# A change to a kernel

A Trainium2 kernel in Tile. Each change is traced through the code before it is run; then its result is given, and at the end why.

## The inputs

From the reference program:

~~~python
kernel_name = 'mk_prb_d1_jaxref_r8_b4c78d'
_drawn_inputs = setup_inputs
def setup_inputs(seed: int=0):
    np.random.seed(seed)
    _w = jnp.asarray
    def _L0_attn_setup():
        import jax, jax.numpy as jnp
        import numpy as np
        B, S, HID = (2, 256, 512)
        H, P, N, G, K = (128, 64, 128, 8, 4)
        INTER = H * P
        CONV_DIM = INTER + 2 * G * N
        CHUNK = 128
        EPS = 1e-05
        DT_MIN, DT_MAX = (0.0, 100.0)
        def _segsum(a):
            c = a.shape[-1]
            s = jnp.cumsum(a, axis=-1)
            diff = s[..., :, None] - s[..., None, :]
            mask = jnp.tril(jnp.ones((c, c), dtype=bool))
            return jnp.where(mask, diff, -jnp.inf)
        key = jax.random.key(seed)
        ks = jax.random.split(key, 4)
        proj = INTER + CONV_DIM + H
        return {'x': jax.random.normal(ks[0], (B, S, HID), jnp.float32), 'in_proj_w': jax.random.normal(ks[1], (proj, HID), jnp.float32) * 0.02, 'conv_w': jax.random.normal(ks[2], (CONV_DIM, 1, K), jnp.float32) * 0.2, 'conv_b': jnp.zeros((CONV_DIM,), jnp.float32), 'dt_bias': jnp.ones((H,), jnp.float32), 'A_log': jnp.log(jnp.arange(1, H + 1, dtype=jnp.float32)), 'D': jnp.ones((H,), jnp.float32), 'norm_w': jnp.ones((INTER,), jnp.float32), 'out_proj_w': jax.random.normal(ks[3], (HID, INTER), jnp.float32) * 0.02}
    _L0_attn_in = _L0_attn_setup()
    def _L0_ffn_setup():
        import jax, jax.numpy as jnp
        import numpy as np
        R = 16
        ALPHA = 32
        SCALING = ALPHA / R
        E = 8
        TOP_K = 2
        key = jax.random.key(seed)
        ks = jax.random.split(key, 5)
        B, S, D = (4, 256, 512)
        x = jax.random.normal(ks[0], (B, S, D), dtype=jnp.float32)
        base_W = jax.random.normal(ks[1], (D, D), dtype=jnp.float32) * 0.02
        router_W = jax.random.normal(ks[2], (E, D), dtype=jnp.float32) * 0.02
        lora_A = jax.random.normal(ks[3], (E, D, R), dtype=jnp.float32) * 0.02
        lora_B = jax.random.normal(ks[4], (E, R, D), dtype=jnp.float32) * 0.02
        return {'x': x, 'base_W': base_W, 'router_W': router_W, 'lora_A': lora_A, 'lora_B': lora_B}
    _L0_ffn_in = _L0_ffn_setup()
    _d = {'L0_attn_x': _L0_attn_in['x'], 'L0_attn_in_proj_w': _L0_attn_in['in_proj_w'], 'L0_attn_conv_w': _L0_attn_in['conv_w'], 'L0_attn_conv_b': _L0_attn_in['conv_b'], 'L0_attn_dt_bias': _L0_attn_in['dt_bias'], 'L0_attn_A_log': _L0_attn_in['A_log'], 'L0_attn_D': _L0_attn_in['D'], 'L0_attn_norm_w': _L0_attn_in['norm_w'], 'L0_attn_out_proj_w': _L0_attn_in['out_proj_w'], 'L0_ffn_base_W': _L0_ffn_in['base_W'], 'L0_ffn_router_W': _L0_ffn_in['router_W'], 'L0_ffn_lora_A': _L0_ffn_in['lora_A'], 'L0_ffn_lora_B': _L0_ffn_in['lora_B']}
    _x0 = _d['L0_attn_x']
    _d['L0_attn_x'] = jax.random.normal(jax.random.fold_in(jax.random.key(seed), 1), (1, 1024, 512), dtype=_x0.dtype)
    del _x0
    return _d
def setup_inputs(seed=0):
    import zlib
    import numpy as np
    out = dict(_drawn_inputs(seed))
    spreads = {'L0_attn_conv_b': (0.0, 0.1),
     'L0_attn_dt_bias': (1.0, 0.6),
     'L0_attn_D': (1.0, 0.2),
     'L0_attn_norm_w': (1.0, 0.2)}
    factors = {'L0_attn_A_log': 8.0, 'L0_ffn_router_W': 2.736}
    for name, (base, spread) in spreads.items():
        noise = np.random.default_rng([zlib.crc32(name.encode()), seed]).standard_normal(out[name].shape)
        drawn = base * np.exp(spread * noise) if base else spread * noise
        out[name] = jnp.asarray(drawn.astype(out[name].dtype))
    for name, factor in factors.items():
        out[name] = (out[name] * factor).astype(out[name].dtype)
    return out
~~~

## The kernel

This version passes the check below. Parts that the changes do not touch are left out, as marked.

~~~python
from contextlib import ExitStack
import concourse.bass as bass
import concourse.tile as tile
from concourse import mybir
from concourse.masks import make_identity
from concourse._compat import with_exitstack
F32 = mybir.dt.float32
FR = mybir.dt.float32r
AF = mybir.ActivationFunctionType
ALU = mybir.AluOpType
AX = mybir.AxisListType
PSUM = bass.MemoryType.PSUM
DRAM = bass.MemoryType.DRAM
P = 128
S = 1024
HID = 512
NK = HID // P
NZ = S // P
H = 128
NB = 64
NU = NB // 2
G = 8
BPG = NB // G
HALF = 512
EPS = 1e-5
E = 8
R = 16
LOG1P = (0.9999999952868719, -0.49999902417180064, 0.33329962268053415, -0.2495413213634476,
         0.19675931467275276, -0.1530557012774992, 0.10603616887810988, -0.056959159243310784,
         0.01985126271217153, -0.003243980880759148)
ALL = -1
ENGINES = ("PE", "ACT", "DVE", "POOL", "SP")
LAG = {(a, b): lag for a, row in dict(PE=(0.0, 0.17, 0.21, 0.2, 0.2), ACT=(0.17, 0.12, 0.12, 0.17, 0.17),
                                      DVE=(0.16, 0.1, 0.125, 0.16, 0.11), POOL=(0.1, 0.08, 0.15, 0.06, 0.02),
                                      SP=(0.05, 0.05, 0.05, 0.05, 0.0)).items() for b, lag in zip(ENGINES, row)}
FREE = 0.17
SWITCH = 1.3
SHORT, LONG, HALVES, MIDDLE = range(4)
TURN = ((0.0, 0.06, 0.145, 0.05), (0.0, 0.0, 0.145, 0.0), (0.19, 0.26, 0.0, 0.15), (0.0, 0.05, 0.145, 0.0))
URGE = dict(w=9.24, part=-0.279, proj=-0.002, evac=-1.876, silu=-2.632, group=-0.486, hT=0.407, xdt=2.385, xf=-1.176,
            split=-0.323, ps=-2.368, st=-1.089, Ll=-7.231, Lr=6.458, Le=2.863, Lm=5.964, el=-2.393, yo=0.086,
            tt=-1.918, y=3.42, yt=-3.901, out=1.039, switch=2.019, short=0.042, long=0.133, halves=-1.335,
            middle=-3.841, leave=2.869, c0=36.517, c=0.019, ffn=32.348, rt=-5.457, la=-0.436, early=-6.249,
            hold=0.232, gate=-0.092, w0=79.012)
CAPS = dict(hs=5, gate=15, ct=2, L=7, e=2, xdt=25, wr=3, wh=3, wl=8, y=4, tt=2, xf=2, mm=13, ts=3, yy=17)
class Buf:
    def __init__(self, kind, name, shape=None, dt=F32):
        self.kind, self.name, self.shape, self.dt = kind, name, shape, dt
        self.slot, self.past, self.left, self.order, self.tile, self.used = None, [], 0, None, None, 0.0
    def __call__(self):
        return self.tile
    def make(self):
        pool = self.kind.pool
        tag = f"{pool.name}{self.slot}"
        self.tile = pool.space.tile(self.shape or [P, pool.elems], self.dt, tag=tag, name=self.name, bufs=1)
class Kind:
    def __init__(self, pool, cap, fifo=True, late=False):
        self.pool, self.cap, self.fifo, self.late = pool, cap, fifo, late
        self.made, self.given, self.live = 0, 0, 0
        pool.kinds.append(self)
class Pool:
    def __init__(self, name, n, elems, space):
        self.name, self.elems, self.space, self.kinds = name, elems, space, []
        self.free = [(0.0, i) for i in range(n)]
    def spare(self):
        return len(self.free) - sum(min(k.cap - k.live, k.made - k.given) for k in self.kinds if not k.late)
class Op:
    __slots__ = ("eng", "dur", "fn", "urge", "deps", "takes", "frees", "port", "table", "lag", "mode", "n", "waits",
                 "after", "ready", "start")
class Plan:
    def __init__(self):
        self.ops = []
    def buf(self, kind, name, *spec):
        b = Buf(kind, name, *spec)
        if kind:
            b.order = kind.made
            kind.made += 1
        return b
    def op(self, eng, dur, fn, r=(), w=(), urge=0.0, take=(), port=False, table=None, lag=None,
           mode=SHORT):
        o = Op()
        o.eng, o.dur, o.fn, o.urge, o.port, o.table, o.lag, o.mode = eng, dur, fn, round(urge, 6), port, table, lag, mode
        o.n, o.deps, o.takes, o.frees = len(self.ops), {}, [], []
        seen = set()
        for refs, write in ((r, False), (w, True), (take, None)):
            for ref in refs:
                b, mask = ref if isinstance(ref, tuple) else (ref, ALL)
                if b not in seen:
                    seen.add(b)
                    b.left += 1
                    o.frees.append(b)
                if write is None:
                    b.past.append((0, o, True))
                    continue
                for m, p, wrote in b.past:
                    if m & mask and (write or wrote) and p is not o:
                        o.deps[p.n] = p
                b.past.append((mask, o, write))
        self.ops.append(o)
        return o
    def run(self):
        for o in self.ops:
            o.waits, o.after, o.ready = len(o.deps), [], 0.0
        for o in self.ops:
            for d in o.deps.values():
                d.after.append(o)
        todo = {e: [] for e in ENGINES}
        until = dict.fromkeys(ENGINES, 0.0)
        for o in self.ops:
            if not o.waits:
                todo[o.eng].append(o)
        port, table, mode, t, order, left = 0.0, None, SHORT, 0.0, [], len(self.ops)
        while left:
            began = False
            soon = 1e30
            for e in ENGINES:
                if until[e] > t + 1e-9:
                    soon = min(soon, until[e])
                    continue
                best, stay = None, False
                for o in todo[e]:
                    same = e == "PE" and o.mode == mode == HALVES
                    if o.ready > t + 1e-9:
                        soon = min(soon, o.ready)
                        stay |= same and o.ready < t + URGE["hold"]
                        continue
                    urge = o.urge
                    if o.table and o.table != table:
                        urge += URGE["switch"]
                    if e == "PE" and o.mode != mode:
                        urge += URGE[("short", "long", "halves", "middle")[o.mode]]
                        if mode == HALVES:
                            urge += URGE["leave"]
                    if best is not None and (best_urge, best.n) <= (urge, o.n):
                        continue
                    if o.port and port > t + 1e-9:
                        soon = min(soon, port)
                        continue
                    wanted = {}
                    for b in o.frees:
                        if b.kind and b.slot is None:
                            wanted.setdefault(b.kind, []).append(b)
                    good, many = True, {}
                    for k, bs in wanted.items():
                        pool = k.pool
                        many[pool] = many.get(pool, 0) + len(bs)
                        if k.live + len(bs) > k.cap or (k.fifo and bs[0].order != k.given):
                            good = False
                            break
                        if k.late and pool.spare() < many[pool]:
                            good = False
                            break
                        ready = sorted(f[0] for f in pool.free)
                        if len(ready) < many[pool]:
                            good = False
                            break
                        if ready[many[pool] - 1] > t + 1e-9:
                            soon = min(soon, ready[many[pool] - 1])
                            stay |= same and ready[many[pool] - 1] < t + URGE["hold"]
                            good = False
                            break
                    if good:
                        best, best_urge = o, urge
                if best is None or stay and best.mode != mode:
                    continue
                o = best
                todo[e].remove(o)
                o.takes = [b for b in o.frees if b.kind and b.slot is None]
                for b in o.takes:
                    k = b.kind
                    k.pool.free.sort()
# ... lines 172 to 174 left out
                dur = o.dur
                if o.table and o.table != table:
                    dur += SWITCH
                    table = o.table
                if e == "PE":
                    dur += TURN[mode][o.mode]
                    mode = o.mode
                o.start = t
                until[e] = t + dur
# ... lines 184 to 188 left out
                soon = min(soon, until[e])
                done = t + (o.lag if o.lag is not None else dur + FREE)
                for b in o.frees:
                    b.left -= 1
# ... lines 193 to 209 left out
def block_kernel(ctx, tc, x, in_w, conv_w, conv_b, dt_bias, A_log, Dv, norm_w, out_w,
                 base_w, router_w, lora_a, lora_b, out):
    nc = tc.nc
    act, dve, pool, pe, sp = nc.scalar, nc.vector, nc.gpsimd, nc.tensor, nc.sync
    const = ctx.enter_context(tc.tile_pool(name="const", bufs=1))
    dram = ctx.enter_context(tc.tile_pool(name="dram", bufs=1, space=DRAM))
    sb = ctx.enter_context(tc.tile_pool(name="sb", bufs=1))
    psum = ctx.enter_context(tc.tile_pool(name="psum", bufs=1, space=PSUM))
    ctx.enter_context(tc.manual_schedule())
    def ctile(shape, name, dt=F32):
        return const.tile(shape, dt, tag=name, name=name)
# ... lines 221 to 229 left out
    cb = ctile([P, 80], "cb")
    nw = ctile([P, NB], "nw")
    dtb = ctile([P, 1], "dtb")
    negA = ctile([P, 1], "negA")
    Dt = ctile([P, NB], "Dt")
    acum_d = dram.tile([H, S], F32, name="acum_d")
    exp_d = dram.tile([H, S], F32, name="exp_d")
    elast_d = dram.tile([H, NZ], F32, name="elast_d")
    g_d = [dram.tile([BPG, P, S], F32, name=f"g_d{g}") for g in range(G)]
    pl = Plan()
    op = pl.op
    xpool = Pool("x", 2, 4096, sb)
    big, wide, small = Pool("big", 30, 1024, sb), Pool("wide", 3, 1792, sb), Pool("small", 15, 512, sb)
    K = {n: Kind(big, CAPS.get(n, 1)) for n in ("hs", "gate", "bT", "ct", "cbm", "bh", "bl", "L", "e", "xdt", "dts", "As",
                                                "dec", "eA")}
    K |= {n: Kind(big, c, late=True) for n, c in dict(ow=8, gr=3, gh=3, gl=3, wb=4, ff=3).items()}
    K |= {n: Kind(xpool, 1) for n in ("xh", "xl")}
    K["ow2"] = Kind(xpool, 2, late=True)
    K |= {n: Kind(wide, 1) for n in ("xdh", "xdl", "st")}
    K |= {n: Kind(small, CAPS[n]) for n in ("wr", "wh", "wl", "y", "tt", "xf")}
    K |= {n: Kind(small, c, late=True) for n, c in dict(acc=8, sq=2, ow_r=4, moe=1, lb=1).items()}
    banks = Pool("banks", 8, HALF, psum)
    K |= {n: Kind(banks, CAPS[n], fifo=False) for n in ("mm", "ts", "yy")}
    for n, k in K.items():
        k.name = n
    def new(kind, name, inner=None, dt=F32, shape=None):
        if inner:
            shape = [P, K[kind].pool.elems // inner, inner]
        return pl.buf(K[kind], name, shape, dt)
    def thing(name):
        return pl.buf(None, name)
    def halves(h):
        return slice(h * HALF, (h + 1) * HALF)
    def zsl(z):
        return slice(z * P, (z + 1) * P)
    def f32(a):
        return a.bitcast(F32)
    def zmask(half):
        return 15 << 4 * half
    CONST, ACUM_D, EXP_D = (thing(n) for n in ("const", "acum_d", "exp_d"))
    XH, XL = new("xh", "xh", S, FR), new("xl", "xl", S, FR)
    G_D = [thing(f"g_d{g}") for g in range(G)]
    def dma(dst, src, lag, **kw):
        return op("SP", 0.45, lambda: sp.dma_start(dst(), src()), lag=lag, **kw)
    def split(raw, hi, lo, urge, dur=(0.53, 1.24)):
        op("ACT", dur[0], lambda: act.activation(hi(), raw(), AF.Copy), r=[raw], w=[hi], take=[lo], urge=urge)
        op("POOL", dur[1], lambda: pool.tensor_tensor(lo(), raw(), f32(hi()), ALU.subtract), r=[raw, hi], w=[lo],
           urge=urge, port=True)
    warm = new("mm", "warm")
    def warm_up(n):
        def go():
            for _ in range(n):
                pe.matmul(warm()[:, :P], ident, ident, start=True, stop=True)
        return go
    op("PE", 6.0, warm_up(12), w=[warm], urge=-9.0)
    wdt, w0 = [[new(k, f"{k}_{n}", P, d) for k, d in (("wr", F32), ("wh", FR), ("wl", FR))] for n in ("dt", "0")]
    root = ctile([P, 1], "root")
    op("ACT", 0.2, lambda: act.activation(root, eps_t, AF.Sqrt), urge=-9.0, table="sqrt")
    norm = ctile([P, 80], "norm")
    xts = [new("hs", f"x{j}", HID) for j in range(4)]
    for n, what in enumerate((0, 1, wdt, 2, 3, w0, 4, 5, 6, 7)):
        lag, urge = 2.64 + (0.3, 0.38)[n > 2] * n + 0.1 * (n > 2), -8.0 + 0.001 * n
        if what in (wdt, w0):
            dma(what[0], lambda row=144 if what is wdt else 0: in_w[row], lag, w=[what[0]], urge=urge)
        else:
            j, i = divmod(what, 2)
            dma(lambda j=j, i=i: xts[j]()[:, i, :], lambda z=what: x[zsl(z), :], lag, w=[(xts[j], 1 << i)], urge=urge)
    def load(*pairs):
        def go():
            for a, b in pairs:
                sp.dma_start(a, b)
        return go
    op("SP", 1.0, load((dtb, dt_bias), (negA, A_log)), w=[(CONST, 1)], urge=-7.9, lag=5.0)
    op("SP", 3.5, load((cw, conv_w), (cb, conv_b), (nw, norm_w), *(
        (Dt[64 * j:64 * j + 64, :], Dv[j:j + 1, :].partition_broadcast(64)) for j in range(2))), w=[(CONST, 2)],
       urge=2.5, lag=6.0)
    split(*wdt, -7.3)
    split(*w0, -6.85)
    for j in range(4):
        xt = xts[j]
        mv, rs, nm, bst = (norm[:, 20 * j + a:20 * j + b] for a, b in ((0, 4), (4, 6), (6, 8), (8, 20)))
        sc, xn = thing(f"scale{j}"), new("L", f"xn{j}", HID)
        ur = -7.0 + 0.01 * j
        def stats(i, xt=xt, mv=mv, bst=bst):
            def go():
                dve.bn_stats(bst[:, 6 * i:6 * i + 6], xt()[:, i, :])
                dve.bn_aggr(mv[:, 2 * i:2 * i + 2], bst[:, 6 * i:6 * i + 6])
            return go
        def scales(mv=mv, rs=rs, nm=nm):
            dve.reciprocal(rs, rs)
            dve.scalar_tensor_tensor(nm, mv[:, 0:4:2], -1.0, rs, ALU.mult, ALU.mult)
# ... lines 321 to 331 left out
        for i in range(2):
            z = 2 * j + i
            tp = new("ts" if i else "yy", f"xT{z}", P)
            def turn(tp=tp, xn=xn, i=i):
                for k in range(NK):
                    pe.transpose(tp()[:, k, :], xn()[:, i, zsl(k)], ident)
            op("PE", 0.436, turn, r=[(xn, 1 << i)], w=[tp], urge=ur)
            op("ACT", 0.48, lambda tp=tp, z=z: act.activation(XH()[:, :, zsl(z)], tp(), AF.Copy), r=[tp],
               w=[(XH, 1 << z)], urge=ur, take=[XL])
            op("DVE", 0.6, lambda tp=tp, z=z: dve.tensor_tensor(XL()[:, :, zsl(z)], tp(), f32(XH()[:, :, zsl(z)]),
                                                                ALU.subtract),
               r=[tp, (XH, 1 << z)], w=[(XL, 1 << z)], urge=ur)
        if j == 0:
            op("PE", 1.4, warm_up(6), r=[xn], w=[warm], urge=-6.995)
    def project(w, acc, half, urge, take=(), quarters=False):
        for q in range(2) if quarters else ():
            def go(q=q):
                n, c = 0, slice(q * 256, q * 256 + 256)
                hi, lo = w[0](), w[1]()
                for a, b in ((hi, XH()), (hi, XL()), (lo, XH())):
                    for k in range(NK):
                        pe.matmul(acc()[:, c], a[:, k, :], b[:, k, halves(half)][:, c], start=n == 0, stop=n == 11)
                        n += 1
            mk = 3 << 4 * half + 2 * q
            op("PE", 1.44, go, r=[w[0], w[1], (XH, mk), (XL, mk)], w=[(acc, 1 << q)], urge=urge,
               take=take if q == 0 else (), mode=LONG)
        for q in () if quarters else range(2):
            def go(q=q):
                n = 6 * q
                hi, lo = w[0](), w[1]()
                for k in (2 * q, 2 * q + 1):
                    for a, b in ((hi, XH()), (hi, XL()), (lo, XH())):
                        pe.matmul(acc(), a[:, k, :], b[:, k, halves(half)], start=n == 0, stop=n == 11)
                        n += 1
            op("PE", 1.36, go, r=[w[0], w[1], (XH, zmask(half)), (XL, zmask(half))], w=[acc], urge=urge,
               take=take if q == 0 else (), mode=LONG)
    dtv, ac, dtu, eT = (new("e", n) for n in ("dt_v", "acum", "dt_u", "eT"))
    us = []
    for half in range(2):
        acc = new("mm", f"pp_dt{half}")
        project(wdt[1:], acc, half, -6.0, quarters=True)
        op("ACT", 0.57, lambda acc=acc, h=half: act.activation(dtv()[:, halves(h)], acc(), AF.Relu, bias=dtb),
           r=[acc, (CONST, 1)], w=[(dtv, zmask(half))], urge=-6.0)
        op("ACT", 0.57, lambda acc=acc: act.activation(acc(), acc(), AF.Abs, bias=dtb), r=[(CONST, 1)], w=[acc], urge=-6.0)
        us.append(acc)
    reset, q = new("L", "reset", P), new("L", "dt_q")
    def reset_ones():
        pool.memset(reset(), 1.0)
        pool.memset(reset()[:, :, 0:1], 0.0)
    def flat(b):
        return b().rearrange("p a b -> p (a b)")
    NEG = thing("negA")
    op("POOL", 1.1, reset_ones, w=[reset], urge=-6.0)
    op("ACT", 0.2, lambda: act.activation(negA, negA, AF.Exp), r=[(CONST, 1), sc], w=[NEG], urge=-5.9, table="exp")
    op("DVE", 0.1, lambda: dve.tensor_scalar(negA, negA, -1.0, None, ALU.mult), w=[NEG], urge=-5.9)
    for half in range(2):
        hv = halves(half)
        mk = zmask(half)
        u = us[half]
        op("ACT", 0.5, lambda u=u: act.activation(u(), u(), AF.Exp, scale=-1.0), w=[u], urge=-5.9, table="exp")
        op("DVE", 0.62, lambda hv=hv, u=u: dve.tensor_scalar(q()[:, hv], u(), LOG1P[-1], None, ALU.mult),
           r=[u], w=[(q, mk)], urge=-5.8)
        for c in LOG1P[-2::-1]:
            op("DVE", 0.66, lambda c=c, hv=hv, u=u: dve.scalar_tensor_tensor(q()[:, hv], q()[:, hv], c, u(), ALU.add,
                                                                             ALU.mult), r=[u], w=[(q, mk)], urge=-5.8)
        op("DVE", 0.6, lambda hv=hv: dve.tensor_tensor(dtv()[:, hv], dtv()[:, hv], q()[:, hv], ALU.add), r=[(q, mk)],
           w=[(dtv, mk)], urge=-5.8, port=True)
        op("DVE", 0.35, lambda hv=hv: dve.tensor_scalar(dtv()[:, hv], dtv()[:, hv], 0.0, 100.0, ALU.max, ALU.min),
           w=[(dtv, mk)], urge=-5.8, port=True)
        op("DVE", 0.6, lambda hv=hv: dve.tensor_scalar(q()[:, hv], dtv()[:, hv], negA, None, ALU.mult),
           r=[(dtv, mk), NEG], w=[(q, mk)], urge=-5.8, port=True)
        op("DVE", 1.15, lambda hv=hv: dve.tensor_tensor_scan(
            ac()[:, hv], flat(reset)[:, hv], q()[:, hv], 0.0, ALU.mult, ALU.add), r=[reset, (q, mk)], w=[(ac, mk)],
            urge=-5.8, port=True)
    dma(lambda: acum_d, ac, 3.0, r=[ac], w=[ACUM_D], urge=-5.7)
    dts, As, dec = (new(n, n, H) for n in ("dts", "As", "dec"))
    eA = new("eA", "eA", NZ)
    def to_time(src, dst, name):
        for half in range(2):
            tp = new(("ts", "yy")[half], f"tt_{name}{half}", P)
            def turn(tp=tp, half=half):
                for z4 in range(4):
                    pe.transpose(tp()[:, z4, :], src()[:, zsl(half * 4 + z4)], ident)
            op("PE", 0.436, turn, r=[(src, zmask(half))], w=[tp], urge=-5.5)
            op("ACT", 0.49, lambda tp=tp, half=half: act.activation(dst()[:, half * 4:half * 4 + 4, :], tp(), AF.Copy),
               r=[tp], w=[(dst, zmask(half))], urge=-5.5)
    to_time(dtv, dts, "dt")
    to_time(ac, As, "As")
    el = ctile([P, NZ], "el")
    EL, EL_D = thing("el"), thing("elast_d")
# ... lines 422 to 433 left out
    def ffn():
        f = URGE["ffn"] + URGE["rt"]
        SM = new("moe", "moe")
        at = [0]
        rt = new("wr", "rt", shape=[P, NK, E])
        hl = ctile([P, 2, NK, E], "rhl", FR)
        RHL = thing("rhl")
        dma(rt, lambda: router_w, 3.0, w=[rt], urge=f - 0.4)
        op("ACT", 0.2, lambda: act.activation(hl[:, 0], rt(), AF.Copy), r=[rt], w=[(RHL, 1)], urge=f - 0.3)
        op("DVE", 0.15, lambda: dve.tensor_tensor(hl[:, 1], rt(), f32(hl[:, 0]), ALU.subtract), r=[rt, (RHL, 1)],
           w=[(RHL, 2)], urge=f - 0.3)
        def take(n, parts=P):
            at[0] += n
            i = at[0]
            return lambda: SM()[:parts, i - n:i]
        expand, iota = take(P, E), take(E)
        def patterns():
            a = expand()
            pool.memset(a, 1.0)
            pool.affine_select(a, a, pattern=[[1, P]], compare_op=ALU.is_ge, fill=0.0, base=0,
                               channel_multiplier=-R)
            pool.affine_select(a, a, pattern=[[-1, P]], compare_op=ALU.is_ge, fill=0.0, base=R - 1,
                               channel_multiplier=R)
            for e in range(E):
                pool.memset(iota()[:, e:e + 1], float(e))
        op("POOL", 4.3, patterns, w=[(SM, 1)], urge=f - 0.3)
        lgT = new("ff", "lgT")
        for half in range(2):
            acc = new("mm", f"pp_rt{half}")
            for qq in range(2):
                def go(qq=qq, acc=acc, half=half):
                    n = 6 * qq
                    for k in (2 * qq, 2 * qq + 1):
                        for a, b in ((hl[:, 0], XH()), (hl[:, 0], XL()), (hl[:, 1], XH())):
                            pe.matmul(acc()[:E, :], a[:, k, :], b[:, k, halves(half)], start=n == 0, stop=n == 11)
                            n += 1
# ... lines 470 to 474 left out
        def turn():
            for z in range(NZ):
                pe.transpose(lp()[:, z * E:(z + 1) * E], lgT()[:E, zsl(z)], ident[:E, :E])
        op("PE", 0.7, turn, r=[lgT], w=[lp], urge=f)
        def sm():
            part = take(NZ * E)
            return lambda: part().rearrange("p (z e) -> p z e", z=NZ)
        def bc(a):
            return a.unsqueeze(2).to_broadcast([P, NZ, E])
# ... lines 484 to 486 left out
        def logits():
            lpv = lp()[:, :NZ * E].rearrange("p (z e) -> p z e", z=NZ)
            dve.tensor_reduce(mx(), lpv, AX.X, ALU.max)
            dve.tensor_tensor(pr(), lpv, bc(mx()), ALU.subtract)
# ... lines 491 to 498 left out
            def first(vmax, idx, onehot, vals):
                dve.tensor_reduce(vmax, vals, AX.X, ALU.max)
                dve.tensor_tensor(onehot, vals, bc(vmax), ALU.not_equal)
                dve.scalar_tensor_tensor(tmp, onehot, float(E), iob, ALU.mult, ALU.add)
                dve.tensor_reduce(idx, tmp, AX.X, ALU.min)
                dve.tensor_tensor(onehot, iob, bc(idx), ALU.is_equal)
# ... lines 505 to 515 left out
        for half in range(2):
            wp = new("ts", f"wp{half}", P)
            def turn(wp=wp, half=half):
                for z4 in range(4):
                    pe.transpose(wp()[:E, z4, :], o1()[:, half * 4 + z4, :], ident)
# ... lines 521 to 530 left out
        la = [new(k, f"{k}_la", P, d) for k, d in (("wr", F32), ("wh", FR), ("wl", FR))]
        dma(la[0], lambda: lora_a, 3.0, w=[la[0]], urge=f - 0.3)
        split(*la, f - 0.1)
        for half in range(2):
            acc = new("mm", f"pp_la{half}")
            project(la[1:], acc, half, f)
            op("DVE", 0.6, lambda acc=acc, half=half: dve.tensor_tensor(
                midT()[:, halves(half)], acc(), midT()[:, halves(half)], ALU.mult), r=[acc], w=[(midT, zmask(half))],
                urge=f)
        f = URGE["ffn"]
        WH = [new("wb", f"{k}_base{i}", HID, FR) for k in ("hi", "lo") for i in range(2)]
        def part(k, low):
            return WH[2 * low + k // 2]()[:, k % 2, :]
        def where(k, low):
            return WH[2 * low + k // 2], 1 << k % 2
        for k in range(NK):
            raw = new("wr", f"bw{k}")
            dma(raw, lambda k=k: base_w[:, k, :], 4.0, w=[raw], urge=f - 0.35)
            op("ACT", 0.53, lambda k=k, raw=raw: act.activation(part(k, 0), raw(), AF.Copy), r=[raw], w=[where(k, 0)],
               urge=f - 0.2)
            op("POOL", 1.24, lambda k=k, raw=raw: pool.tensor_tensor(part(k, 1), raw(), f32(part(k, 0)), ALU.subtract),
               r=[raw, where(k, 0)], w=[where(k, 1)], urge=f - 0.2, port=True)
        for z in range(NZ):
            acc, xa = new("mm", f"pf{z}"), accs[z]
            for qq in range(2):
                def go(qq=qq, acc=acc, z=z):
                    n = 6 * qq
                    for k in (2 * qq, 2 * qq + 1):
                        for a, low in ((XH(), 0), (XL(), 0), (XH(), 1)):
                            pe.matmul(acc(), a[:, k, zsl(z)], part(k, low), start=n == 0, stop=False)
                            n += 1
                    if qq:
                        pe.matmul(acc(), midT()[:, zsl(z)], lb(), start=False, stop=True)
                op("PE", 1.4 + 0.44 * qq, go, r=[*WH, (XH, 1 << z), (XL, 1 << z), midT, lb], w=[acc],
                   urge=f + 0.001 * z, mode=LONG)
            dma(xa, lambda z=z: x[zsl(z), :], 4.0, w=[xa], urge=f - 0.1)
            op("DVE", 0.6, lambda acc=acc, xa=xa: dve.tensor_tensor(xa(), acc(), xa(), ALU.add), r=[acc], w=[xa],
               urge=f)
    def block(u, i, row, ci, kind, name):
        urge = u + 0.16 * i
        raw, hi, lo = (new(k, f"{k}{row}", P, d) for k, d in (("wr", F32), ("wh", FR), ("wl", FR))) if row else w0
        if row:
            dma(raw, lambda: in_w[row], 3.6, w=[raw], urge=urge + URGE["w"])
            split(raw, hi, lo, urge + URGE["part"])
        dst = new(kind, name)
        for half in range(2):
            acc = new("mm", f"pp_r{row}_{half}")
            project((hi, lo), acc, half, urge + URGE["proj"], take=[dst] if not half else (),
                    quarters=row == 0)
            start = half * HALF
            if ci is None:
                op("ACT", 0.48, lambda acc=acc, half=half: act.activation(dst()[:, halves(half)], acc(), AF.Silu),
                   r=[acc], w=[(dst, 1 << half)], urge=urge + URGE["evac"], table="silu")
                continue
            n0 = min(HALF, S - start - 3)
# ... lines 586 to 588 left out
            op("ACT", 0.68, lambda acc=acc, s=start, n=n0: act.activation(
                dst()[:, s + 3:s + 3 + n], acc()[:, :n], AF.Identity, bias=cb[:, ci:ci + 1], scale=cw[:, ci, 0:1]),
                r=[acc, CONST], w=[(dst, 1 << half)], urge=urge + URGE["evac"])
            for k in range(1, 4):
                def tap(k=k, acc=acc, start=start):
                    j = 3 - k
                    n = min(HALF, S - start - j)
                    d = dst()[:, start + j:start + j + n]
                    dve.scalar_tensor_tensor(d, acc()[:, :n], cw[:, ci, k:k + 1], d, ALU.mult, ALU.add)
                op("DVE", 0.66, tap, r=[acc, CONST], w=[(dst, (1 << half) | 4)], urge=urge + URGE["evac"])
        if ci is not None:
            op("ACT", 0.97, lambda: act.activation(dst(), dst(), AF.Silu), w=[dst], urge=urge + URGE["silu"],
               table="silu")
        return dst
    class Obj:
        pass
    groups = [Obj() for _ in range(G)]
    def group(g, u):
        gr = groups[g]
        urge = u + 0.16 + URGE["group"]
# ... lines 609 to 611 left out
        for hf in range(2):
            zs = slice(hf * 4, hf * 4 + 4)
            acc = new("mm", f"bt{g}_{hf}", P)
            def turn(acc=acc, hf=hf):
                for z4 in range(4):
                    pe.transpose(acc()[:, z4, :], gr.B()[:, zsl(hf * 4 + z4)], ident)
# ... lines 618 to 620 left out
            op("DVE", 0.6, lambda acc=acc, zs=zs: dve.tensor_tensor(
                gr.bl()[:, zs, :], acc(), f32(gr.bh()[:, zs, :]), ALU.subtract), r=[acc, (gr.bh, zmask(hf))],
                w=[(gr.bl, zmask(hf))], urge=urge)
        for hf in range(2):
            zs = slice(hf * 4, hf * 4 + 4)
            acc = new("mm", f"cb{g}_{hf}", P)
            def products(acc=acc, hf=hf):
                for z4 in range(4):
                    z = zsl(hf * 4 + z4)
                    pe.matmul(acc()[:, z4, :], gr.B()[:, z], gr.C()[:, z], start=True, stop=True)
            op("PE", 0.9, products, r=[gr.B, gr.C], w=[acc], urge=urge, take=[gr.cbm] if not hf else ())
            op("DVE", 0.6, lambda acc=acc, zs=zs: dve.tensor_tensor(
                gr.cbm()[:, zs, :], acc(), tri.unsqueeze(1).to_broadcast([P, 4, P]), ALU.mult), r=[acc],
                w=[(gr.cbm, zmask(hf))], urge=urge)
    def scan(u, hs, gate):
        g, gr = u // 4, groups[u // 4]
        def at(what):
            return u + URGE[what]
        xdh, xdl = (new(n, f"{n}{u}", 256, FR) for n in ("xdh", "xdl"))
        st = new("st", f"st{u}", 256)
        xdt = [new("xdt", f"xdt{u}_{j}", P) for j in range(2)]
        M = []
        for a in range(4):
            h = 4 * u + a
            L = new("L", f"L{h}", P)
            M.append(L)
            dma(lambda L=L: flat(L), lambda h=h: acum_d[h].partition_broadcast(P), 6.0, r=[ACUM_D], w=[L],
                urge=at("Ll") + 0.05 * a)
            for hf in range(2):
                def relu(L=L, h=h, hf=hf):
                    for z in range(hf * 4, hf * 4 + 4):
                        act.activation(L()[:, z, :], L()[:, z, :], AF.Relu, bias=As()[:, z, h:h + 1], scale=-1.0)
                op("ACT", 1.18, relu, r=[As], w=[(L, zmask(hf))], urge=at("Lr") + 0.05 * a)
            op("ACT", 0.97, lambda L=L: act.activation(L(), L(), AF.Exp, scale=-1.0), w=[L], urge=at("Le") + 0.05 * a,
               table="exp")
            op("DVE", 1.14, lambda L=L: dve.tensor_tensor(L(), L(), gr.cbm(), ALU.mult), r=[gr.cbm], w=[L],
               urge=at("Lm") + 0.05 * a, port=True)
        for j in range(2):
            b = 2 * u + j
            cols = slice(j * P, (j + 1) * P)
            for hf in range(2):
                tp = new("ts", f"hT{b}_{hf}", P)
                n = 4 - hf
                zs4, zs = slice(hf * 4, hf * 4 + 4), slice(hf * 4, hf * 4 + n)
                mk = zmask(hf)
                late = 0.02 * (2 * j + hf)
                def turn(tp=tp, hf=hf, j=j):
                    for z4 in range(4):
                        pe.transpose(tp()[:, z4, :], hs[j]()[:, zsl(hf * 4 + z4)], ident)
                op("PE", 0.436, turn, r=[hs[j]], w=[tp], urge=at("hT") + late, take=[xdt[j]] if not hf else ())
                op("DVE", 0.6, lambda tp=tp, j=j, b=b, zs4=zs4: dve.tensor_tensor(
                    xdt[j]()[:, zs4, :].rearrange("p z (a c) -> p z a c", a=2),
                    tp().rearrange("p z (a c) -> p z a c", a=2),
                    dts()[:, zs4, 2 * b:2 * b + 2].unsqueeze(3).to_broadcast([P, 4, 2, 64]), ALU.mult),
                    r=[tp, dts], w=[(xdt[j], mk)], urge=at("xdt") + late)
                xf = new("xf", f"xf{b}_{hf}", shape=[P, n, P])
                op("POOL", 1.0 if n == 4 else 0.8, lambda xf=xf, j=j, b=b, zs=zs, n=n: pool.tensor_tensor(
                    xf().rearrange("p z (a c) -> p z a c", a=2),
                    xdt[j]()[:, zs, :].rearrange("p z (a c) -> p z a c", a=2),
                    dec()[:, zs, 2 * b:2 * b + 2].unsqueeze(3).to_broadcast([P, n, 2, 64]), ALU.mult),
                    r=[(xdt[j], mk), dec], w=[xf], urge=at("xf") + late, port=True)
                op("ACT", 0.54 if n == 4 else 0.44, lambda xf=xf, zs=zs, cols=cols: act.activation(
                    xdh()[:, zs, cols], xf(), AF.Copy), r=[xf], w=[(xdh, mk << 8 * j)], urge=at("split") + late)
                op("POOL", 1.24 if n == 4 else 0.96, lambda xf=xf, zs=zs, cols=cols: pool.tensor_tensor(
                    xdl()[:, zs, cols], xf(), f32(xdh()[:, zs, cols]), ALU.subtract), r=[xf, (xdh, mk << 8 * j)],
                    w=[(xdl, mk << 8 * j)], urge=at("split") + late, port=True)
        for i in range(4):
            zz = [z for z in (2 * i, 2 * i + 1) if z < NZ - 1]
            pt = new("ts", f"ps{u}_{i}", 256)
            mk = sum(0x101 << z for z in zz)
            def products(pt=pt, zz=zz):
                for z in zz:
                    for n, (a, b) in enumerate(((gr.bh, xdh), (gr.bl, xdh), (gr.bh, xdl))):
                        pe.matmul(pt()[:, z % 2, :], a()[:, z, :], b()[:, z, :], start=n == 0, stop=n == 2)
            op("PE", 0.36 * len(zz), products, r=[(gr.bh, mk & 255), (gr.bl, mk & 255), (xdh, mk), (xdl, mk)], w=[pt],
               urge=at("ps") + 0.02 * i, take=[st] if not i else (), mode=MIDDLE)
            def steps(pt=pt, zz=zz):
                for z in zz:
                    if z == 0:
                        dve.tensor_copy(st()[:, 0, :], pt()[:, 0, :])
                        continue
                    for a in range(4):
                        c = slice(a * 64, a * 64 + 64)
                        dve.scalar_tensor_tensor(st()[:, z, c], st()[:, z - 1, c], eA()[:, 4 * u + a, z:z + 1],
                                                 pt()[:, z % 2, c], ALU.mult, ALU.add)
            op("DVE", sum(0.45 if z == 0 else 0.77 for z in zz), steps, r=[pt, eA], w=[(st, mk & 255)],
               urge=at("st") + 0.02 * i)
        for j in range(2):
            b = 2 * u + j
            e = new("e", f"e{b}")
            for a in range(2):
                dma(lambda e=e, a=a: e()[64 * a:64 * a + 64, P:],
                    lambda a=a, j=j: exp_d[4 * u + 2 * j + a, P:].partition_broadcast(64), 4.8, r=[EXP_D],
                    w=[(e, 1 << a)], urge=at("el") + 0.1 * j)
            for hf in range(2):
                late = 0.04 * (2 * j + hf)
                part = slice(0 if hf else P, HALF)
                n = 4 if hf else 3
                yo, tt = new("yy", f"yo{b}_{hf}"), new("tt", f"tt{b}_{hf}")
                yp, yt = new("yy", f"y{b}_{hf}"), new("y", f"yt{b}_{hf}")
                def off(yo=yo, hf=hf, j=j):
                    for z4 in range(4):
                        z = hf * 4 + z4
                        if z:
                            for a in range(2):
                                c = j * P + 64 * a
                                pe.matmul(yo()[64 * a:64 * a + 64, zsl(z4)], st()[:, z - 1, c:c + 64], gr.C()[:, zsl(z)],
                                          start=True, stop=True)
                op("PE", 0.218 * n, off, r=[(st, 0x78 if hf else 7), gr.C], w=[yo], urge=at("yo") + late, take=[tt],
                   mode=HALVES)
                op("DVE", 0.6 if n == 4 else 0.47, lambda yo=yo, tt=tt, part=part, e=e, hf=hf: dve.tensor_tensor(
                    tt()[:, part], yo()[:, part], e()[:, halves(hf)][:, part], ALU.mult), r=[yo, e], w=[tt],
                    urge=at("tt") + late)
                def diag(yp=yp, hf=hf, j=j):
                    for z4 in range(4):
                        z = hf * 4 + z4
                        for a in range(2):
                            pe.matmul(yp()[64 * a:64 * a + 64, zsl(z4)], xdt[j]()[:, z, 64 * a:64 * a + 64],
                                      M[2 * j + a]()[:, z, :], start=True, stop=True)
                op("PE", 0.875, diag, r=[(xdt[j], zmask(hf)), *((M[i], zmask(hf)) for i in (range(4) if j == 0 else (2, 3)))], w=[yp],
                   urge=at("y") + late, take=[yt], mode=HALVES)
                op("DVE", 0.66, lambda yp=yp, yt=yt, j=j, b=b, hf=hf: dve.scalar_tensor_tensor(
                    yt(), hs[j]()[:, halves(hf)], Dt[:, b:b + 1], yp(), ALU.mult, ALU.add), r=[hs[j], yp, CONST],
                    w=[yt], urge=at("yt") + late)
                op("POOL", 1.25 if n == 4 else 0.97, lambda yt=yt, tt=tt, part=part: pool.tensor_tensor(
                    yt()[:, part], yt()[:, part], tt()[:, part], ALU.add), r=[tt], w=[yt], urge=at("out") + late,
                    port=True)
                op("POOL", 1.24, lambda yt=yt, j=j, hf=hf: pool.tensor_tensor(
                    gate[j]()[:, halves(hf)], yt(), gate[j]()[:, halves(hf)], ALU.mult), r=[yt],
                    w=[(gate[j], 1 << hf)], urge=at("out") + late, port=True)
            dma(lambda b=b: g_d[g][b % BPG], gate[j], 3.5, r=[gate[j]], w=[(G_D[g], 1 << b % BPG)],
                urge=at("out") + 0.04 * j)
    def gates(u, base):
        return [block(base + URGE["gate"], 2 + j, 2 * u + j, None, "gate", f"g{2 * u + j}") for j in range(2)]
# ... lines 755 to 758 left out
        hs = [block(u, j, 64 + 2 * u + j, 2 * u + j, "hs", f"h{2 * u + j}") for j in range(2)]
# ... lines 760 to 764 left out
    for g in range(G):
# ... lines 766 to 779 left out
            op("DVE", 0.66, lambda raw=raw, hi=hi, lo=lo, at=b % per, scale=scale: dve.scalar_tensor_tensor(
                lo()[:, at, :], raw(), scale, f32(hi()[:, at, :]), ALU.mult, ALU.subtract),
                r=[raw, (hi, 1 << b % per), CONST], w=[(lo, 1 << b % per)], urge=urge, port=True)
        pos, many = {}, 4 if g < G - 1 else 2
        for z in range(NZ):
# ... lines 785 to 792 left out
            op("DVE", 1.15, lambda raw=raw, gh=gh, gl=gl: dve.tensor_tensor(gl(), raw(), f32(gh()), ALU.subtract),
               r=[raw, gh], w=[gl], urge=urge, port=True)
            op("ACT", 0.97, lambda raw=raw: act.activation(raw(), raw(), AF.Square), w=[raw], urge=urge)
            op("DVE", 1.93, lambda raw=raw, sq=sq, at=z % many: dve.tensor_reduce(
                sq()[:, at, :], raw().rearrange("p b t -> p t b"), AX.X, ALU.add), r=[raw], w=[(sq, 1 << z % many)],
                urge=urge)
            po = new("mm", f"po{g}_{z}")
            pairs = [(a, b, k) for a, k in ((gh, 0), (gl, 0), (gh, 1)) for b in range(BPG)]
            for q4 in range(4):
                def go(q4=q4, po=po, pairs=pairs, g=g, per=per):
                    for n in range(6 * q4, 6 * q4 + 6):
                        a, b, k = pairs[n]
                        pe.matmul(po(), a()[:, b, :], wts[g, b // per][k]()[:, b % per, :], start=n == 0, stop=n == 23)
# ... lines 806 to 808 left out
            if z % many == many - 1:
# ... lines 810 to 812 left out
                RS = thing(f"rs{g}_{z}")
                def sums(vp=vp, sq=sq, many=many):
                    for j in range(many):
                        pe.transpose(vp()[:, j, :], sq()[:, j, :], ident)
                op("PE", 0.109 * many, sums, r=[sq], w=[vp], urge=urge + URGE["c"] - 0.1)
                op("DVE", 0.1 + 0.13 * many, lambda vp=vp, rs=rs, many=many: dve.tensor_reduce(
                    rs, vp()[:, 0:many, :], AX.X, ALU.add), r=[vp], w=[RS], urge=urge)
# ... lines 820 to 822 left out
                for j in range(many):
                    zz = first + j
                    op("DVE", 0.67, lambda zz=zz, j=j, rs=rs, p=pos[zz]: dve.scalar_tensor_tensor(
                        accs[zz](), p(), rs[:, j:j + 1], accs[zz](), ALU.mult, ALU.add), r=[pos[zz], RS],
                        w=[accs[zz]], urge=urge)
                    if g == G - 1:
                        dma(lambda zz=zz: out[zsl(zz), :], accs[zz], 3.0, r=[accs[zz]], urge=urge)
    for o in pl.run():
        for b in o.takes:
# ... lines 832 to 834 left out
def kernel(L0_attn_x, L0_attn_in_proj_w, L0_attn_conv_w, L0_attn_conv_b, L0_attn_dt_bias,
           L0_attn_A_log, L0_attn_D, L0_attn_norm_w, L0_attn_out_proj_w, L0_ffn_base_W,
           L0_ffn_router_W, L0_ffn_lora_A, L0_ffn_lora_B):
    import numpy as np
    import concourse.bacc as bacc
    from concourse.bass_utils import run_bass_kernel_spmd
    def rows(a, k):
        a = np.asarray(a)
        return a.reshape(k, P, -1).transpose(1, 0, 2)
    arrs = [
        ("x", np.asarray(L0_attn_x).reshape(S, HID)),
        ("in_w", np.asarray(L0_attn_in_proj_w).reshape(145, P, NK, P).transpose(0, 3, 2, 1)),
        ("conv_w", rows(np.asarray(L0_attn_conv_w).reshape(-1, 4), 80)),
        ("conv_b", np.asarray(L0_attn_conv_b).reshape(80, P).T),
        ("dt_bias", np.asarray(L0_attn_dt_bias).reshape(P, 1)),
        ("A_log", np.asarray(L0_attn_A_log).reshape(P, 1)),
        ("Dv", np.asarray(L0_attn_D).reshape(NB, 2).T),
        ("norm_w", np.asarray(L0_attn_norm_w).reshape(NB, P).T),
        ("out_w", np.asarray(L0_attn_out_proj_w).T.reshape(G, BPG, P, HID).transpose(0, 2, 1, 3)),
        ("base_w", rows(np.asarray(L0_ffn_base_W).T, NK)),
        ("router_w", rows(np.asarray(L0_ffn_router_W).T, NK)),
        ("lora_a", rows(np.asarray(L0_ffn_lora_A).transpose(1, 0, 2).reshape(HID, E * R), NK)),
        ("lora_b", np.asarray(L0_ffn_lora_B).reshape(E * R, HID)),
    ]
    nc = bacc.Bacc("TRN2", target_bir_lowering=False, num_devices=1)
    arrays, args = {}, []
    for name, a in arrs:
        a = np.ascontiguousarray(a)
        arrays[name] = a
        args.append(nc.dram_tensor(name, a.shape, mybir.dt.from_np(a.dtype), kind="ExternalInput").ap())
    o = nc.dram_tensor("out", (S, HID), F32, kind="ExternalOutput").ap()
    with tile.TileContext(nc) as tc:
        block_kernel(tc, *args, o)
    r = run_bass_kernel_spmd(nc, [arrays], core_ids=[0])
    return r.results[0]["out"].reshape(1, S, HID)
~~~

## The check

Each version is built for the chip and then run in the instruction-level simulator with its race detector on. The run must end, and the outputs must be finite and agree with the reference within bounds. A version can fail by a data race, a semaphore race, a deadlock, NaN or inf, wrong values, a read of memory that it has not written, or a refusal by the build. The simulator fills memory that was never written with NaN and refuses most reads of bytes that still belong to an earlier tile. Tile gives a tile its slot at its first write; tiles of one tag take their slots in the order in which the code first writes them, while other ready work may be reordered; a deadlock over slots is found when the kernel is built.

## Change 1, to the kernel above

~~~diff
--- before.py
+++ after.py
@@ -37,12 +37,13 @@
 SWITCH = 1.3
 SHORT, LONG, HALVES, MIDDLE = range(4)
 TURN = ((0.0, 0.06, 0.145, 0.05), (0.0, 0.0, 0.145, 0.0), (0.19, 0.26, 0.0, 0.15), (0.0, 0.05, 0.145, 0.0))
-URGE = dict(w=9.24, part=-0.279, proj=-0.002, evac=-1.876, silu=-2.632, group=-0.486, hT=0.407, xdt=2.385, xf=-1.176,
-            split=-0.323, ps=-2.368, st=-1.089, Ll=-7.231, Lr=6.458, Le=2.863, Lm=5.964, el=-2.393, yo=0.086,
-            tt=-1.918, y=3.42, yt=-3.901, out=1.039, switch=2.019, short=0.042, long=0.133, halves=-1.335,
-            middle=-3.841, leave=2.869, c0=36.517, c=0.019, ffn=32.348, rt=-5.457, la=-0.436, early=-6.249,
-            hold=0.232, gate=-0.092, w0=79.012)
-CAPS = dict(hs=5, gate=15, ct=2, L=7, e=2, xdt=25, wr=3, wh=3, wl=8, y=4, tt=2, xf=2, mm=13, ts=3, yy=17)
+URGE = dict(w=7.817, part=0.222, proj=0.131, evac=-1.842, silu=-1.123, group=-0.804, hT=1.008, xdt=3.348, xf=-1.319,
+            split=-0.118, ps=-0.694, st=-2.635, Ll=-3.162, Lr=6.497, Le=4.057, Lm=4.775, el=-3.828, yo=0.609,
+            tt=-2.766, y=2.748, yt=-2.885, out=1.656, switch=1.934, c0=42.058, c=0.038, ffn=32.076, rt=-4.015,
+            la=-1.567, early=-6.492, hold=-0.32, gate=0.13, w0=74.69, SL=0.263, SH=-0.478, SM=-3.128, LS=0.013,
+            LH=-0.478, LM=-3.128, HS=3.642, HL=3.892, HM=0.501, MS=0.013, ML=0.263, MH=-0.478, hold2=0, late=0.02,
+            late2=0.04)
+CAPS = dict(hs=5, gate=10, ct=2, L=7, e=2, xdt=24, wr=3, wh=3, wl=12, y=4, tt=2, xf=2, mm=15, ts=3, yy=10)
 class Buf:
     def __init__(self, kind, name, shape=None, dt=F32):
         self.kind, self.name, self.shape, self.dt = kind, name, shape, dt
@@ -119,18 +120,16 @@
                     continue
                 best, stay = None, False
                 for o in todo[e]:
-                    same = e == "PE" and o.mode == mode == HALVES
+                    same = e == "PE" and o.mode == mode != LONG
                     if o.ready > t + 1e-9:
                         soon = min(soon, o.ready)
-                        stay |= same and o.ready < t + URGE["hold"]
+                        stay |= same and o.ready < t + URGE["hold" if mode == HALVES else "hold2"]
                         continue
                     urge = o.urge
                     if o.table and o.table != table:
                         urge += URGE["switch"]
                     if e == "PE" and o.mode != mode:
-                        urge += URGE[("short", "long", "halves", "middle")[o.mode]]
-                        if mode == HALVES:
-                            urge += URGE["leave"]
+                        urge += URGE["SLHM"[mode] + "SLHM"[o.mode]]
                     if best is not None and (best_urge, best.n) <= (urge, o.n):
                         continue
                     if o.port and port > t + 1e-9:
@@ -156,7 +155,7 @@
                             break
                         if ready[many[pool] - 1] > t + 1e-9:
                             soon = min(soon, ready[many[pool] - 1])
-                            stay |= same and ready[many[pool] - 1] < t + URGE["hold"]
+                            stay |= same and ready[many[pool] - 1] < t + URGE["hold" if mode == HALVES else "hold2"]
                             good = False
                             break
                     if good:
@@ -281,14 +280,14 @@
             for _ in range(n):
                 pe.matmul(warm()[:, :P], ident, ident, start=True, stop=True)
         return go
-    op("PE", 6.0, warm_up(12), w=[warm], urge=-9.0)
+    op("PE", 5.9, warm_up(13), w=[warm], urge=-9.0)
     wdt, w0 = [[new(k, f"{k}_{n}", P, d) for k, d in (("wr", F32), ("wh", FR), ("wl", FR))] for n in ("dt", "0")]
     root = ctile([P, 1], "root")
     op("ACT", 0.2, lambda: act.activation(root, eps_t, AF.Sqrt), urge=-9.0, table="sqrt")
     norm = ctile([P, 80], "norm")
     xts = [new("hs", f"x{j}", HID) for j in range(4)]
-    for n, what in enumerate((0, 1, wdt, 2, 3, w0, 4, 5, 6, 7)):
-        lag, urge = 2.64 + (0.3, 0.38)[n > 2] * n + 0.1 * (n > 2), -8.0 + 0.001 * n
+    for n, what in enumerate((0, 1, 2, 3, wdt, 4, w0, 5, 6, 7)):
+        lag, urge = (2.65, 2.95, 4.3, 4.85, 5.9, 5.65, 6.8, 5.65, 5.9, 6.15)[n], -8.0 + 0.001 * n
         if what in (wdt, w0):
             dma(what[0], lambda row=144 if what is wdt else 0: in_w[row], lag, w=[what[0]], urge=urge)
         else:
@@ -303,7 +302,7 @@
     op("SP", 3.5, load((cw, conv_w), (cb, conv_b), (nw, norm_w), *(
         (Dt[64 * j:64 * j + 64, :], Dv[j:j + 1, :].partition_broadcast(64)) for j in range(2))), w=[(CONST, 2)],
        urge=2.5, lag=6.0)
-    split(*wdt, -7.3)
+    split(*wdt, -6.994)
     split(*w0, -6.85)
     for j in range(4):
         xt = xts[j]
@@ -345,16 +344,14 @@
             op("PE", 1.4, warm_up(6), r=[xn], w=[warm], urge=-6.995)
     def project(w, acc, half, urge, take=(), quarters=False):
         for q in range(2) if quarters else ():
-            def go(q=q):
-                n, c = 0, slice(q * 256, q * 256 + 256)
-                hi, lo = w[0](), w[1]()
-                for a, b in ((hi, XH()), (hi, XL()), (lo, XH())):
+            mk = 3 << 4 * half + 2 * q
+            for n, (a, b) in enumerate(((w[0], XH), (w[0], XL), (w[1], XH))):
+                def go(c=slice(q * 256, q * 256 + 256), n=n, a=a, b=b):
                     for k in range(NK):
-                        pe.matmul(acc()[:, c], a[:, k, :], b[:, k, halves(half)][:, c], start=n == 0, stop=n == 11)
-                        n += 1
-            mk = 3 << 4 * half + 2 * q
-            op("PE", 1.44, go, r=[w[0], w[1], (XH, mk), (XL, mk)], w=[(acc, 1 << q)], urge=urge,
-               take=take if q == 0 else (), mode=LONG)
+                        pe.matmul(acc()[:, c], a()[:, k, :], b()[:, k, halves(half)][:, c], start=n + k == 0,
+                                  stop=n + k == NK + 1)
+                op("PE", 0.48, go, r=[a, (b, mk)], w=[(acc, 1 << q)], urge=urge, take=take if q + n == 0 else (),
+                   mode=LONG)
         for q in () if quarters else range(2):
             def go(q=q):
                 n = 6 * q
@@ -570,7 +567,7 @@
         urge = u + 0.16 * i
         raw, hi, lo = (new(k, f"{k}{row}", P, d) for k, d in (("wr", F32), ("wh", FR), ("wl", FR))) if row else w0
         if row:
-            dma(raw, lambda: in_w[row], 3.6, w=[raw], urge=urge + URGE["w"])
+            dma(raw, lambda: in_w[row], 6.5 if row < 4 else 3.6, w=[raw], urge=urge + URGE["w"])
             split(raw, hi, lo, urge + URGE["part"])
         dst = new(kind, name)
         for half in range(2):
@@ -663,7 +660,7 @@
                 n = 4 - hf
                 zs4, zs = slice(hf * 4, hf * 4 + 4), slice(hf * 4, hf * 4 + n)
                 mk = zmask(hf)
-                late = 0.02 * (2 * j + hf)
+                late = URGE["late"] * (2 * j + hf)
                 def turn(tp=tp, hf=hf, j=j):
                     for z4 in range(4):
                         pe.transpose(tp()[:, z4, :], hs[j]()[:, zsl(hf * 4 + z4)], ident)
@@ -703,7 +700,7 @@
                         c = slice(a * 64, a * 64 + 64)
                         dve.scalar_tensor_tensor(st()[:, z, c], st()[:, z - 1, c], eA()[:, 4 * u + a, z:z + 1],
                                                  pt()[:, z % 2, c], ALU.mult, ALU.add)
-            op("DVE", sum(0.45 if z == 0 else 0.77 for z in zz), steps, r=[pt, eA], w=[(st, mk & 255)],
+            op("DVE", sum(0.45 if z == 0 else 0.77 for z in zz), steps, r=[pt, eA, (st, 1 << zz[0] >> 1)], w=[(st, mk & 255)],
                urge=at("st") + 0.02 * i)
         for j in range(2):
             b = 2 * u + j
@@ -713,7 +710,7 @@
                     lambda a=a, j=j: exp_d[4 * u + 2 * j + a, P:].partition_broadcast(64), 4.8, r=[EXP_D],
                     w=[(e, 1 << a)], urge=at("el") + 0.1 * j)
             for hf in range(2):
-                late = 0.04 * (2 * j + hf)
+                late = URGE["late2"] * (2 * j + hf)
                 part = slice(0 if hf else P, HALF)
                 n = 4 if hf else 3
                 yo, tt = new("yy", f"yo{b}_{hf}"), new("tt", f"tt{b}_{hf}")
~~~

### Trace

1. The diff, hunk by hunk.
- `URGE`/`CAPS`: priorities retuned. Keys `short`, `long`, `halves`, `middle`, `leave` go; twelve two-letter keys, `hold2`, `late`, `late2` arrive. Caps: gate 15→10, xdt 25→24, wl 8→12, mm 13→15, yy 17→10.
- `run`: the `hold` test and the PE mode-change lookup use the new keys.
- `warm_up(13)`, duration 5.9: one more matmul into bank tile `warm`.
- Input loads: order `(0, 1, 2, 3, wdt, 4, w0, 5, 6, 7)`, with a lag table.
- `split(*wdt, -6.994)`: priority only.
- `project`, quarters form: each 256-column piece of `acc` becomes three ops instead of one.
- `block`: planned lag 6.5 for rows below 4.
- `late`, `late2`: priority offsets.
- `steps`: an added plan read `(st, 1 << zz[0] >> 1)`.

2. Are all looked-up keys present? `"SLHM"[mode] + "SLHM"[o.mode]` is read only when the modes differ, giving SL SH SM LS LH LM HS HL HM MS ML MH. All twelve are in the dict, and so are `hold2`, `late` and `late2`. No printed line still uses a removed key.

3. Can the scheduler stall on `stay`? With `hold=-0.32`, the test `o.ready < t - 0.32` sits inside the branch `o.ready > t + 1e-9`, so it is never true. With `hold2=0` it is likewise never true. `stay` stays False, so a ready op is never held back. That closes the hold change.

4. Caps and slots. Pool sizes are unchanged (big 30, wide 3, small 15, banks 8), so no bytes grow. mm=15 and yy=10 exceed the 8 banks, but a take also needs a free bank in `pool.free`. Non-late caps of small now total 3+3+12+4+2+2=26 against 22 before; `spare()` takes `min(k.cap - k.live, k.made - k.given)`, so the reservation shrinks as the remaining buffers run out. Gate at 10 holds five pairs, and each is released after its `g_d` DMA. The bookkeeping of takes is partly left out; the printed lines show no new cycle.

5. Load order. `wr` is a fifo kind: wdt is made first, w0 second, and SP priorities `-8.0 + 0.001 * n` issue wdt at n=4 and w0 at n=6. `hs` buffers x0..x3 are first written at n=0, 2, 5, 8, in creation order. `divmod(what, 2)` for 0..7 still covers both halves of each `xts[j]`. The lag table has ten entries for n=0..9. Lags are planning numbers; the real waits come from the builder's dependency tracking. Closed.

6. Warm-up: thirteen matmuls with start and stop into one tile, each overwriting. Harmless.

7. `project`, flags and operands. For n=0..2 and k=0..3: `start=n + k == 0` holds only at n=0,k=0; `stop=n + k == NK + 1` is 5, met only at n=2,k=3. Defaults bind `c`, `n`, `a`, `b`, so no late binding occurs. `a()` and `b()` are FR tiles `[P, NK, P]` and `[P, NK, S]`; the output is `[P, 256]` fp32. The pairs are hi·XH, hi·XL, lo·XH, as before. Each op reads `a` and `(b, mk)` with mk = 3 << (4*half+2q): q=0, half=0 covers z 0,1; q=1, half=1 covers z 6,7. The take of `dst` falls at q+n==0. Evacuations read `acc` with mask ALL, so they wait for all six ops.

8. Can the two quarters interleave in one bank? `acc` is 512 fp32, one 2 KiB bank. The PSUM page of the Trainium skill says a starting matmul clears the written bits of the whole bank over its quadrants, so a start by q=1 in the middle of q=0 would make q=0's next product overwrite its sum. The plan masks `1 << q` are disjoint, so no edge orders q=0,n=2 before q=1,n=0. Previously a quarter was one op and could not be split. The danger is real, and only the planned order can close it.

9. When would it happen? Priorities are equal, and ties take the lower `o.n`, so q=0 goes first whenever it is ready. Interleaving needs q=0's next op unready while q=1's first has its XH columns.
 - dt, half 0: SP issues every 0.45, so x2 lands near 0.9+4.3=5.2, x3 near 6.2 and wdt near 1.8+5.9=7.7. The hi copy takes 0.53 and lo 1.24, so lo is ready near 9.8. XH z=3 needs statistics after 6.2, root, scale, normalise, transpose and a 0.48 copy: roughly 9.5 to 10. The two times are close.
 - Half 1: lo is present long before; XL z=5 precedes XH z=7 in the ordering.
 - Row 0: w0 lands near 9.5 and its lo near 11.5 to 12; until then the PE has dt work at priority -6.0, ahead of 0.131.
 The statistics and normalise lines are partly left out (321 to 331), so the exact order cannot be fixed. The suspicion stays open, as a possible fault and not a certain one.

10. `steps` read. For zz=(0,1) the mask is 1>>1=0, so no edge; for (2,3) it is 2, the z=1 slot; for (4,5) it is 8; for (6,) it is 32. Each is the z-1 slot that `scalar_tensor_tensor` reads as `st()[:, z - 1, c]`, written by the preceding `steps`. The edge now forces the chain, which with new `st` priorities is stricter than before. Closed, and it removes a hazard.

11. Weighing. Keys, holds, load order, flags and state chain all close. The riskiest access is q=1's starting matmul into a bank where q=0 may be open. It is met only if the planner finds hi·XH of q=1 ready before lo; the tie rule on `o.n` favours q=0, and the estimated times put the events about level. A pass is slightly likelier.

Verdict before the run: it passes the check (chance of passing: 57 in 100).

### Result

The version passed the check.

## Why change 1 passed

A near version read memory that it had not written, or went out of bounds:

~~~text
RuntimeError: Attempt to read data for sbuf tensor st1_1294 (id: 145) accessed memory that's potentially conflicting with
  - st0_996 (line 55, id: 119)
~~~

From that version to this one (the hunks that bear on the fault; 12 others are left out):

~~~diff
--- before.py
+++ after.py
@@ -240,5 +239,5 @@
     op = pl.op
     xpool = Pool("x", 2, 4096, sb)
-    big, wide, small = Pool("big", 33, 1024, sb), Pool("wide", 3, 1792, sb), Pool("small", 15, 512, sb)
+    big, wide, small = Pool("big", 30, 1024, sb), Pool("wide", 3, 1792, sb), Pool("small", 15, 512, sb)
     K = {n: Kind(big, CAPS.get(n, 1)) for n in ("hs", "gate", "bT", "ct", "cbm", "bh", "bl", "L", "e", "xdt", "dts", "As",
                                                 "dec", "eA")}
@@ -704,5 +701,5 @@
                         dve.scalar_tensor_tensor(st()[:, z, c], st()[:, z - 1, c], eA()[:, 4 * u + a, z:z + 1],
                                                  pt()[:, z % 2, c], ALU.mult, ALU.add)
-            op("DVE", sum(0.45 if z == 0 else 0.77 for z in zz), steps, r=[pt, eA], w=[(st, mk & 255)],
+            op("DVE", sum(0.45 if z == 0 else 0.77 for z in zz), steps, r=[pt, eA, (st, 1 << zz[0] >> 1)], w=[(st, mk & 255)],
                urge=at("st") + 0.02 * i)
         for j in range(2):
~~~

The easiest place to break is the state chain. `steps` computes `st()[:, z, c]` from `st()[:, z - 1, c]`, yet for `st` its plan entry used to declare only `w=[(st, mk & 255)]`. Those masks are 3, 12, 48 and 64, all disjoint. `Plan.op` adds an edge only where `m & mask` is nonzero, so nothing ordered one trip before the next. Only planned priorities and times did.

The added read `(st, 1 << zz[0] >> 1)` gives masks 0, 2, 8 and 32. The last three meet the preceding writers' 3, 12 and 48, so every trip follows the one it reads from.

The near version lacks that read. Its message, a read of `st1` in bytes belonging to `st0`, fits a later trip emitted before the trip that writes its `z - 1` slice. The other reader, `off`, declares 7 and 0x78, which cover its slices. The message names no instruction, so the exact trip is only likely.

The kernel before the change also lacked the edge and passed: with `Pool("big", 30, ...)` its planned order happened to be right. The near version had 33; its priorities are in hunks that are not printed.

The rule comes from the code (an undeclared read gets no edge) and the message (here the read of another tile's bytes was refused).

On a chip. No chip run of this version is shown, and a pass in the simulator leaves that open.

The trace in hindsight. Step 10 decided it: it recounts masks 0, 2, 8, 32 correctly and says the edge "removes a hazard". Step 11 nevertheless ranked the `project` bank first.

Step 9 is false in "ahead of 0.131". Row 0 is a gate block with `i` = 2, so its priority is its base + 0.13 + 0.32 + 0.131 = base + 0.581, and the base is in left-out lines. Its other times rest on estimates and left-out lines.

The doubt of steps 8 and 9 is real in the code: quarter masks 1 and 2 share no edge in one bank. The passing version has that gap. The pass shows only that this plan's order gave right values in the simulator; other plans are not run.

To carry over. When a change retunes a planner's priorities or pool sizes, check that each op declares every slice it reads, including the previous step of a recurrence, because disjoint write masks order nothing.
